# A change to a kernel

A Trainium2 kernel in raw Bass. Each change is traced through the code before it is run; then its result is given, and at the end why.

## The inputs

The reference program's inputs, by name, type and shape:

~~~text
L0_attn_x: float32 [16, 512, 128]
L0_attn_Wq: float32 [128, 128]
L0_attn_Wk: float32 [32, 128]
L0_attn_Wv: float32 [32, 128]
L0_attn_Wo: float32 [128, 128]
L0_attn_q_gain: float32 [16]
L0_attn_pair_mix: float32 [8, 2, 2]
L0_ffn_router_w: float32 [8, 128]
L0_ffn_w_gate: float32 [8, 256, 128]
L0_ffn_w_up: float32 [8, 256, 128]
L0_ffn_w_down: float32 [8, 128, 256]
~~~

## The kernel

This version passes the check below. Parts that the changes do not touch are left out, as marked.

~~~python
from contextlib import ExitStack
import concourse.bass as bass
import numpy as np
from concourse import mybir
F32 = mybir.dt.float32
F32R = mybir.dt.float32r
BF16 = mybir.dt.bfloat16
I32 = mybir.dt.int32
U32 = mybir.dt.uint32
ALU = mybir.AluOpType
ACT = mybir.ActivationFunctionType
AX = mybir.AxisListType
P = 128
SEQS, SEQ = 16, 512
DIM, HEADS, KV, HD = 128, 16, 4, 8
J = HEADS // KV
WIN = 32
CH = P // WIN
TPS = SEQ // P
NT = SEQS * TPS
TOK = SEQS * SEQ
QF, KF = HEADS * HD, KV * HD
RF = QF + KF
HF = RF // 2
PF = 3 * HF + KF
TX = 3 * P
# ... lines 27 to 49 stand in the diff
    t = tile(s, lag)
    return t // TPS if t is not None and t % TPS == TPS - 1 else None
def upto(s, lag):
    return min(max(s - lag + 1, 0), NT)
def batches(s):
# ... lines 55 to 60 stand in the diff
    eng.sem_inc(passed, 1)
def wait(eng, sem, value):
    if value > 0:
        eng.wait_ge(sem, value)
def run(eng, chain):
    count = [0]
    def link(ins):
        count[0] += 1
        ins.then_inc(chain, 1)
        eng.wait_ge(chain, count[0])
    return link
def kernel_body(nc, x, w_proj, rope, gain, wo_self, wo_pair, mix_self, mix_pair, w_router,
                w_gu, w_dn, ident_in, oneblk_in, eyes_in, masks_in, selg_in, tri_in, region_in, cells_in, out):
    xs_dram = nc.dram_tensor("expert_in", (BASE * P, DIM), F32, kind="Internal").ap()
    ys_dram = nc.dram_tensor("expert_out", (NB * P, DIM), F32, kind="Internal").ap()
# ... lines 76 to 79 left out
    with ExitStack() as ctx:
        def sb(name, shape, dt=F32):
            return ctx.enter_context(nc.sbuf_tensor(name, shape, dt))
        def sem(name):
            return ctx.enter_context(nc.semaphore(name))
# ... lines 85 to 93 left out
        ident = sb("ident", [P, P])
# ... lines 95 to 98 left out
        region = sb("region", [P, EXP])
        cells = sb("cells", [P, 2 * CELLS + 2 + EXP + 2 * NB])
        zero = sb("zero", [P, DIM])
# ... lines 102 to 124 left out
        both = sb("both", [P, 2, TPS + 1, EXP], BF16)
        rk, prod = sb("rk", [P, TPS, EXP]), sb("prod", [P, 2, TPS, EXP])
        slot_r = sb("slot_r", [P, 4, TPS * 2], U32)
# ... lines 128 to 143 stand in the diff
        xb, xbT = sb("xb", [P, U, DIM]), sb("xbT", [P, 4, P])
        sil, h, hT = sb("sil", [P, 2, FF]), sb("h", [P, 4, FF]), sb("hT", [P, 4, FF])
        yb = sb("yb", [P, U, DIM])
        ga = sb("ga", [P, 8, 2, DIM])
        acc, oo = sb("acc", [P, 2, DIM]), sb("oo", [P, 4, DIM])
        chb = ctx.enter_context(nc.psum_tensor("chb", [P, CH, 512], F32))
        pp, pv, tp, pm = (ctx.enter_context(nc.psum_tensor(n, [P, 512], F32))
# ... lines 151 to 156 stand in the diff
        rt_chain, tb_chain = sem("rt_chain"), sem("tb_chain")
        rec_ok, acc_ok = sem("rec_ok"), sem("acc_ok")
        ln1_stats, rstd1, nb1_ok, act_ln = sem("ln1_stats"), sem("rstd1"), sem("nb1_ok"), sem("act_ln")
        ln2_stats, rstd2, nb2_ok = sem("ln2_stats"), sem("rstd2"), sem("nb2_ok")
        xh_ok, batch_done, xyT_ok, proj_done = sem("xh_ok"), sem("batch_done"), sem("xyT_ok"), sem("proj_done")
        v_ok, t12_ok, ss_ok, rms_ok = sem("v_ok"), sem("t12_ok"), sem("ss_ok"), sem("rms_ok")
        t3_ok, t4_ok, tr_ok = sem("t3_ok"), sem("t4_ok"), sem("tr_ok")
        kp_in = [sem(f"kprev_in{n}") for n in range(8)]
        scores_done, max_ok, tm_done, stm_ok = sem("scores_done"), sem("max_ok"), sem("tm_done"), sem("stm_ok")
        exp_ok, pv_done, nd_ok, y_ok = sem("exp_ok"), sem("pv_done"), sem("nd_ok"), sem("y_ok")
        wo_done, x2_ok, xn2_ok, lg_done = sem("wo_done"), sem("x2_ok"), sem("xn2_ok"), sem("lg_done")
        lg_read, dd_ok, ee_ok, both_ok = sem("lg_read"), sem("dd_ok"), sem("ee_ok"), sem("both_ok")
        rank_done, rank_read, slot_ok = sem("rank_done"), sem("rank_read"), sem("slot_ok")
        scat = [sem(f"scattered{n}") for n in range(4)]
        cols_ok, colsT_done, tabs_ok, tail_ok, tail_in = (sem(n) for n in (
            "cols_ok", "colsT_done", "tabs_ok", "tail_ok", "tail_in"))
        xb_in = [sem(f"xb_in{n}") for n in range(U)]
        yb_out = [sem(f"yb_out{n}") for n in range(4)]
        bt_done, xbT_ok, gu_done, sil_ok, h_ok = (sem(n) for n in ("bt_done", "xbT_ok", "gu_done", "sil_ok", "h_ok"))
        ht_done, hT_ok, dn_done, yb_ok = sem("ht_done"), sem("hT_ok"), sem("dn_done"), sem("yb_ok")
# ... lines 177 to 183 stand in the diff
                     (region, region_in), (cells, cells_in))
        CONSTS = len(constants) * 16
# ... lines 186 to 189 left out
        def _(sp):
# ... lines 191 to 193 left out
            def step(s):
                q = group(s, 1)
                if q is not None and q + 4 < SEQS:
                    sp.wait_ge(ln1_stats, (TPS + 1) * (q + 1))
                    load_x(q + 4)
                q = group(s, L_XT + 1)
                if q is not None:
                    sp.wait_ge(v_ok, (q + 1) * TPS)
                    sp.dma_start(v_dram[q * SEQ:(q + 1) * SEQ, :].rearrange("(t p) f -> p t f", p=P),
                                 vtok[:, q % 2 * TPS:(q % 2 + 1) * TPS, :]).then_inc(v_saved, 16)
                t = tile(s, L_TR)
                if t is not None:
                    r = t % 8
                    sp.wait_ge(tr_ok, t + 1)
                    sp.dma_start(qk[WIN:P, r, 2 * P:3 * P], qk[0:P - WIN, r, P:2 * P]).then_inc(kp_in[r], 16)
                    if t % TPS:
                        sp.dma_start(qk[0:WIN, r, 2 * P:3 * P], qk[P - WIN:P, r - 1, P:2 * P]).then_inc(kp_in[r], 16)
                q = group(s, L_XT + 2)
                if q is not None:
                    sp.wait_ge(v_saved, (q + 1) * 16)
                    wait(sp, pv_done, (q - 1) * TPS)
                    src = v_dram[q * SEQ:(q + 1) * SEQ, :].rearrange("(t c k) f -> k t c f", c=CH, k=WIN)
                    for g in range(KV):
                        sp.dma_start(vext[g * WIN:(g + 1) * WIN, q % 2 * TPS:(q % 2 + 1) * TPS, :,
                                          g * HD:(g + 1) * HD],
                                     src[:, :, :, g * HD:(g + 1) * HD]).then_inc(v_in, 16)
            for q in range(4):
                load_x(q)
            sp.wait_ge(zero_ok, 1)
            for n in range(SPARE):
# ... lines 224 to 241 stand in the diff
                        at = pair[0] & BASE - 1
                    else:
                        at = (pair[0] >> BASE.bit_length() - 1) & BASE - 1
                    wait(sp, bt_done, b - U + 1)
                    sp.dma_start(xb[:, b % U, :], xs_rows[bass.ds(at, 1), :, :].rearrange("o p d -> (o p) d"))\
                      .then_inc(xb_in[b % U], 16)
                b = block_at(s, B_STORE)
                if b is not None and b % 2:
                    k = b % U - 1
                    sp.wait_ge(yb_ok, b + 1)
                    sp.dma_start(ys_dram[(b - 1) * P:(b + 1) * P, :].rearrange("(n p) d -> p n d", p=P),
                                 yb[:, k:k + 2, :]).then_inc(yb_out[k // 2], 16)
            def store_out(k):
                sp.wait_ge(comb_ok, k + 2)
                par = k % 4 // 2
# ... lines 257 to 262 stand in the diff
                if u == 6 and i >= 0 and s < NB:
                    store_out(i * TPS)
            for k in range((NB // U - C_FIRST) * TPS, NT, 2):
                store_out(k)
            for n in range(2):
                sp.wait_ge(stored[n], NT // 4 * 16)
        @block.scalar
        def _(act):
# ... lines 271 to 284 left out
            def step(s):
# ... lines 286 to 342 left out
                q = group(s, L_RT + 3)
                if q is not None:
                    act.wait_ge(dd_ok, q + 1)
# ... lines 346 to 352 stand in the diff
                if b is not None:
                    act.wait_ge(gu_done, b + 1)
# ... lines 355 to 357 left out
                if b is not None:
                    act.wait_ge(ht_done, b + 1)
                    wait(act, dn_done, b - 3)
                    nc.scalar.copy(hT[:, b % 4, :], chb[:, 2 + b % 2, 0:FF]).then_inc(hT_ok, 1)
                b = block_at(s, B_BT)
# ... lines 363 to 381 stand in the diff
                    last = nc.tensor.transpose(tp[:, 0:P], xh[:, tx % 4, :], ident[:, :])
                if ty is not None:
                    pe.wait_ge(y_ok, ty + 1)
                    last = nc.tensor.transpose(tp[:, P:2 * P], y[:, ty % 2, :], ident[:, :])
                if t2 is not None:
                    pe.wait_ge(xn2_ok, t2 + 1)
                    last = nc.tensor.transpose(tp[:, 2 * P:TX], xn2[:, t2 % 16, :], ident[:, :])
                if last is not None:
                    last.then_inc(batch_done, 1)
# ... lines 391 to 422 left out
            def attend(s):
# ... lines 424 to 445 left out
                if b is not None:
# ... lines 447 to 450 left out
                    for half in range(2):
                        for c in range(CH):
                            last = nc.tensor.matmul(chb[:, c, (2 + half) * P:(3 + half) * P],
                                                    qk[rows[c], b % 8, (1 + half) * P:(2 + half) * P],
# ... lines 455 to 462 stand in the diff
                if batches(s) > batches(s - 1):
                    pe.wait_ge(xyT_ok, batches(s))
                t = tile(s, L_XT)
                if t is not None:
                    wait(pe, t12_ok, t)
                    nc.tensor.matmul(pp[:, 0:PF], xyT[:, s % 2, 0:P], wp[:, :], start=True, stop=True)\
                      .then_inc(proj_done, 1)
                wait(pe, x2_ok, upto(s - 1, L_TY))
                wait(pe, lg_read, upto(s - 1, L_RT) // TPS)
                wait(pe, rank_read, upto(s - 1, L_RANK) // TPS)
                t = tile(s, L_RT)
                if t is not None:
                    v = t % TPS
                    nc.tensor.matmul(pm[:, LG + v * EXP:LG + (v + 1) * EXP], xyT[:, s % 2, 2 * P:TX], wr[:, :],
                                     start=True, stop=True).then_inc(lg_done, 1)
                q = group(s, L_RANK)
                if q is not None:
                    rank(q)
                t = tile(s, L_TY)
                if t is not None:
                    nc.tensor.matmul(pm[:, 0:DIM], xyT[:, s % 2, P:2 * P], wo[:, :], start=True, stop=True)\
                      .then_inc(wo_done, 1)
                t = tile(s, L_MAX)
                if t is not None:
                    pe.wait_ge(max_ok, 2 * t + 2)
                    nc.tensor.transpose(tp[:, TX:TX + P], mx[:, t % 4, :, :].rearrange("p c n -> p (c n)"),
# ... lines 489 to 501 stand in the diff
                return word[b // U] >> b % U * (EXP - 1).bit_length() & EXP - 1
            def slot(s):
                b = block_at(s, B_GU)
                if b is not None:
                    e = expert(b)
                    pe.wait_ge(xbT_ok, b + 1)
# ... lines 508 to 513 stand in the diff
                if b is not None:
                    pe.wait_ge(h_ok, b + 1)
                    wait(pe, hT_ok, b - 1)
                    for k in range(2):
                        last = nc.tensor.transpose(chb[:, 2 + b % 2, k * P:(k + 1) * P],
                                                   h[:, b % 4, k * P:(k + 1) * P], ident[:, :])
                    last.then_inc(ht_done, 1)
# ... lines 521 to 528 stand in the diff
                    pe.wait_ge(hT_ok, b + 1)
                    wait(pe, yb_ok, b - 1)
                    for k in range(2):
                        last = nc.tensor.matmul(dn_ps[b % 2][:, 0:DIM], hT[:, b % 4, k * P:(k + 1) * P],
# ... lines 533 to 542 stand in the diff
            dve.wait_ge(c_attn, CONSTS)
            for u in range(TPS):
                for n in range(2):
                    q_part = tab[:, u, n, :].rearrange("p (a x) -> p a x", a=2)[:, :, 0:QF // 2]
                    nc.vector.tensor_tensor(q_part, q_part, gn[:, :, :], ALU.mult)
            nc.vector.tensor_copy(base[:, 0, :], region[:, :]).then_inc(c_mem, 1)
            nc.vector.tensor_scalar(wor[:, :], wop[:, :], mixp[:, 0:1], None, ALU.mult).then_inc(wor_ok, 1)
            dve.wait_ge(wor_ok, 1)
            nc.vector.scalar_tensor_tensor(out=wo[:, :], in0=wos[:, :], scalar=mixs[:, 0:1], in1=wor[:, :],
                                           op0=ALU.mult, op1=ALU.add).then_inc(c_mem, 1)
            first_slot = cells[:, 0:CELLS]
# ... lines 554 to 560 stand in the diff
            def chosen(q, n):
                dve.wait_ge(rt_chain, q * RT_OPS + n)
            def copy_logits(q):
                dve.wait_ge(lg_done, (q + 1) * TPS)
                wait(dve, rt_chain, q * RT_OPS)
# ... lines 566 to 620 left out
            def kept_sums(q):
                chosen(q, 14)
                nc.vector.tensor_reduce(sums[:, :, :], keep[:, :, :, :], AX.X, ALU.add).then_inc(rt_chain, 1)
            def weights(q):
                chosen(q, 16)
                nc.vector.reciprocal(w12[:, q * TPS:(q + 1) * TPS, :].rearrange("p v k -> p k v"), sums[:, :, :])\
                  .then_inc(rt_chain, 1)
# ... lines 628 to 636 stand in the diff
                nc.vector.tensor_tensor(prod[:, :, :, :], oh[:, q % 2, :, :, :],
                                        rk[:, :, :].unsqueeze(1).to_broadcast([P, 2, TPS, EXP]), ALU.mult)\
                  .then_inc(rt_chain, 1)
            def slots(q):
                chosen(q, 15)
                nc.vector.tensor_reduce(slot_all[:, q, :].rearrange("p (v k) -> p k v", k=2), prod[:, :, :, :],
                                        AX.X, ALU.add).then_inc(rt_chain, 1)
# ... lines 644 to 662 left out
            def step(s):
# ... lines 664 to 782 left out
                if t is not None:
                    wait(dve, ln2_stats, t // TPS * (TPS + 1))
                    dve.wait_ge(x2_ok, t + 1)
                    apart(dve, passed)
# ... lines 787 to 856 stand in the diff
                    dve.wait_ge(sil_ok, b + 1)
                    wait(dve, ht_done, b - 3)
                    nc.vector.tensor_tensor(h[:, b % 4, :], sil[:, b % 2, :], chb[:, b % 2, FF:2 * FF],
                                            ALU.mult).then_inc(h_ok, 1)
# ... lines 861 to 865 left out
            def combine(k):
                m, r = k // 8, k % 8
                dve.wait_ge(gath[r], (m + 1) * 32)
                wait(dve, comb_ok, k - 1)
                nc.vector.scalar_tensor_tensor(out=acc[:, r % 2, :], in0=ga[:, r, 0, :], scalar=w12[:, k, 0:1],
                                               in1=xa[:, k, :], op0=ALU.mult, op1=ALU.add).then_inc(acc_ok, 1)
                dve.wait_ge(acc_ok, k + 1)
                wait(dve, stored[r % 4 // 2], (m * 2 + r // 4) * 16)
                nc.vector.scalar_tensor_tensor(out=oo[:, r % 4, :], in0=ga[:, r, 1, :], scalar=w12[:, k, 1:2],
# ... lines 875 to 881 stand in the diff
            for k in range(done, NT):
                combine(k)
        @block.gpsimd
        def _(pool):
            nc.gpsimd.memset(vext[:, :, :, :], 0.0).then_inc(c_mem, 1)
            nc.gpsimd.memset(qk[0:WIN, :, 2 * P:3 * P], 0.0).then_inc(c_mem, 1)
            def scatter(t, k):
                q, v = t // TPS, t % TPS
                nc.gpsimd.indirect_dma_start(
                    xs_dram, bass.IndirectOffsetOnAxis(ap=slot_r[:, q % 4, 2 * v + k:2 * v + k + 1], axis=0),
                    xn2[:, t % 16, :], None).then_inc(scat[q % 4], 16)
            def step(s):
                out_t = tile(s, L_SCAT)
                t = tile(s, L_RMS)
                if t is not None:
# ... lines 897 to 902 stand in the diff
                    scatter(out_t, 0)
                if t is not None:
                    pool.wait_ge(t3_ok, t + 1)
                    pool.wait_ge(rms_ok, t + 1)
                    wait(pool, tr_ok, t - 3)
                    src = t3[:, r, :].rearrange("p (a h d) -> p a h d", a=2, d=HD // 2)
                    nc.gpsimd.tensor_tensor(
                        tq[:, r, 0:QF].rearrange("p (h a d) -> p a h d", a=2, d=HD // 2), src[:, :, 0:HEADS, :],
                        rr[:, r, 0:HEADS].unsqueeze(1).unsqueeze(3).to_broadcast([P, 2, HEADS, HD // 2]), ALU.mult)
                    nc.gpsimd.tensor_tensor(
                        tq[:, r, QF:].rearrange("p (g z) -> p g z", g=KV)[:, :, 0:HD]
                        .rearrange("p g (a d) -> p a g d", a=2), src[:, :, HEADS:, :],
                        rr[:, r, HEADS:].unsqueeze(1).unsqueeze(3).to_broadcast([P, 2, KV, HD // 2]), ALU.mult)\
                      .then_inc(t4_ok, 1)
                if out_t is not None:
                    scatter(out_t, 1)
# ... lines 919 to 948 stand in the diff
    qrow = np.array([h * HD + d for h in heads for d in range(HD)])
    half = [np.array([h * HD + n * HD // 2 + d for h in heads for d in range(HD // 2)]) for n in range(2)]
    khalf = [np.array([g * HD + n * HD // 2 + d for g in range(KV) for d in range(HD // 2)]) for n in range(2)]
    partner = np.array([(h ^ 1) * HD + d for h in heads for d in range(HD)])
# ... lines 953 to 955 left out
    low, high = (np.concatenate([wq[half[n]], wk[khalf[n]]]) for n in range(2))
# ... lines 957 to 968 left out
def _constants():
# ... lines 970 to 977 left out
    own = np.arange(KF) // HD
    q, k = np.arange(WIN)[:, None], np.arange(WIN)[None, :]
    cur, old, none = np.where(k <= q, 0, NEG), np.where(k > q, 0, NEG), np.full((WIN, WIN), NEG)
    forms = []
    for prev_s, prev_t in ((old, old.T), (none, old.T), (old, none)):
        forms.append(np.concatenate([np.tile(m, (1, 4)) for m in (cur, prev_s, cur.T, prev_t)], 1))
    selg = np.zeros((CH, WIN, KV, WIN))
    for g in range(KV):
        selg[:, g, g] = 1
# ... lines 987 to 993 stand in the diff
    return {
        "rope": rope.reshape(TPS, P, 2, RF).transpose(1, 0, 2, 3),
        "ident_in": np.eye(P, dtype=f),
        "oneblk_in": np.repeat(np.repeat(np.eye(KV), WIN, 0), HD, 1).astype(f),
        "eyes_in": np.tile(np.eye(WIN), (CH, 4)).astype(bfloat16),
        "masks_in": np.tile(np.stack(forms, 1), (CH, 1, 1)).astype(bfloat16),
# ... lines 1000 to 1019 left out
~~~

## The check

Each version is built for the chip and then run in the instruction-level simulator with its race detector on. The run must end, and the outputs must be finite and agree with the reference within bounds. A version can fail by a data race, a semaphore race, a deadlock, NaN or inf, wrong values, a read of memory that it has not written, or a refusal by the build. The simulator fills memory that was never written with NaN and refuses most reads of bytes that still belong to an earlier tile. The race detector takes semaphore waits and drains, with what follows from them, as order. Queue order serves between TensorE's matmuls and transposes, except in the row-tile case below; on another engine it does not order a compute instruction's write after an earlier compute instruction's read, whatever the distance. It also counts as data races, when nothing orders them, two engines on one PSUM bank and 32-partition quadrant, reads included; two matmuls from different row tiles of one tiling mode into one bank and quadrant; and two Pool instructions in which different Q7 cores both read or both write the same 16 partitions, the cores being counted from each operand's start partition. A wait on an engine's compute instruction covers its earlier compute instructions. Most reads of SBUF or PSUM bytes last written under another tensor's name are refused, padding included.

## Change 1, to the kernel above

~~~diff
--- before.py
+++ after.py
@@ -27,23 +27,31 @@
 EXP, FF = 8, 256
 CAP = TOK + P
 SLACK = EXP * (P - 1) // P
-NB = 2 * NT + SLACK + 1
+SPLIT = 12
+PARTS = ((0, SPLIT), (SPLIT, SEQS))
+NBS = tuple(2 * TPS * (q1 - q0) + SLACK + 1 for q0, q1 in PARTS)
+NBA, NB = NBS[0], sum(NBS)
 JITTER = 2.0 * 0.01
 RT_OPS = 18
 SPARE = 8
 ROWS = EXP * CAP + SPARE * P
 BASE = 1024
 CELLS = SEQS * EXP
+MOST = SPLIT * EXP
+PAD = 64
 U = 8
 RMS_EPS, LN_EPS = 1e-6, 1e-5
 NEG = -1.7e38
-assert NB % U == 0 and KF == WIN and QF == P
+assert NBA % U == 0 and NB % U == 0 and NBA <= P and MOST <= 2 * PAD and KF == WIN and QF == P
 (L_XH, L_XT, L_RMS, L_TR, L_S, L_MAX, L_ST, L_EXP, L_PV) = (5, 6, 7, 8, 9, 10, 11, 12, 13)
 (L_TY, L_XN2, L_TX2, L_RT, L_RANK, L_SCAT) = (14, 19, 20, 20, 23, 27)
 STEPS = NT + L_SCAT
 (B_LOAD, B_BT, B_GU, B_HT, B_DN, B_STORE) = (0, 3, 5, 6, 7, 8)
-C_FIRST = 4
+C_FIRST = 5
 MEM = 8
+S_MOE = NT + L_PV
+QUICK = 6
+T_STEP, T_SLOT, T_COLS = 71, 22, 44
 def tile(s, lag):
     return s - lag if 0 <= s - lag < NT else None
 def group(s, lag):
@@ -55,6 +63,11 @@
     return min(max(s - L_XT + 1, 0), NT + L_TX2 - L_XT)
 def scores(s):
     return min(max(s - L_S + 1, 0), NT + L_ST - L_S)
+def drain_at(i):
+    k = i if i <= QUICK else QUICK + (i - QUICK) // 2 if (i - QUICK) % 2 == 0 else None
+    return S_MOE + k if k is not None and S_MOE + k < STEPS else None
+def last_step(i):
+    return max(d for d in map(drain_at, range(i + 1)) if d is not None)
 def block_at(s, lag):
     return s - lag if 0 <= s - lag < NB else None
 def apart(eng, passed):
@@ -128,16 +141,16 @@
         slot_all = sb("slot_all", [P, SEQS, TPS * 2])
         w12 = sb("w12", [P, NT, 2])
         base = sb("base", [P, SEQS + 1, EXP])
-        cnt, cnt_i, cb = sb("cnt", [P, CELLS]), sb("cnt_i", [P, CELLS], I32), sb("cb", [P, CELLS])
-        start, nblk = sb("start", [P, CELLS]), sb("nblk", [P, CELLS])
-        cum, low = ([sb(f"{name}{n}", [P, CELLS]) for n in range(2)] for name in ("cum", "low"))
+        cnt, cnt_i, cb = sb("cnt", [P, EXP + MOST]), sb("cnt_i", [P, MOST], I32), sb("cb", [P, EXP + CELLS])
+        scan = sb("scan", [P, 5, PAD + MOST])
+        aligned, begin = sb("aligned", [P, EXP]), sb("begin", [P, MOST])
         limits, shifts = sb("limits", [P, SEQS, 2 * EXP]), sb("shifts", [P, SEQS, 2 * EXP])
         jumps = sb("jumps", [P, SEQS, 2 * EXP])
         past = sb("past", [P, SEQS, 2 * TPS, 2 * EXP])
         row_all = sb("row_all", [P, NT, 2], U32)
-        off, delta = sb("off", [P, CELLS + 1]), sb("delta", [P, CELLS])
-        ind, cols = sb("ind", [P, 4, CELLS]), sb("cols", [P, 4])
-        tabs, tail = sb("tabs", [1, NB // 2], I32), sb("tail", [1, EXP], I32)
+        off, delta = sb("off", [P, MOST + 1]), sb("delta", [P, MOST])
+        ind, cols = sb("ind", [P, 2, MOST]), sb("cols", [P, 2])
+        tabs, tail = sb("tabs", [1, NB // 2], I32), sb("tail", [1, 2, EXP], I32)
         pairs, pair_sum = sb("pairs", [1, NB // 2, 2]), sb("pair_sum", [1, NB // 2])
         digits, packed = sb("digits", [1, NB // U, U]), sb("packed", [1, NB // U], I32)
         summed = sb("summed", [1, NB // U])
@@ -151,6 +164,7 @@
                           for n in ("pp", "pv", "tp", "pm"))
         LG, PREF, TOT = P, P + TPS * EXP, P + 2 * TPS * EXP
         c_attn, c_moe, c_mem, c_zero = (sem(n) for n in ("const_attn", "const_moe", "const_mem", "const_zero"))
+        pads_ok, aligned_ok = sem("pads_ok"), sem("aligned_ok")
         passed, zero_ok, wor_ok = sem("passed"), sem("zero_ok"), sem("wor_ok")
         x_in = [sem(f"x_in{n}") for n in range(4)]
         v_saved, v_in = sem("v_saved"), sem("v_in")
@@ -177,7 +191,7 @@
         limits_ok, row_chain, comb_ok = sem("limits_ok"), sem("row_chain"), sem("comb_ok")
         gath = [sem(f"gathered{n}") for n in range(2 * TPS)]
         stored = [sem(f"stored{n}") for n in range(2)]
-        bt_ps, dn_ps = (tp, pm), (pp, pv)
+        dn_ps, cols_ps = (pp, pv), (pp, pm)
         constants = ((ident, ident_in), (wp, w_proj), (tab, rope), (gn, gain), (wos, wo_self),
                      (wop, wo_pair), (mixs, mix_self), (mixp, mix_pair), (wr, w_router),
                      (oneblk, oneblk_in), (eyes, eyes_in), (masks, masks_in), (selg, selg_in), (tri, tri_in),
@@ -224,18 +238,24 @@
                 sp.dma_start(xs_dram[EXP * CAP + n * P:EXP * CAP + (n + 1) * P, :], zero[:, :]).then_inc(c_zero, 16)
             for s in range(STEPS):
                 step(s)
+            def clear_tail(part, e):
+                at = sp.value_load(tail[0:1, part, e:e + 1], min_val=0, max_val=EXP * CAP)
+                sp.dma_start(xs_dram[bass.ds(at, P), :], zero[:, :]).then_inc(tail_in, 16)
+            def dispatched(part):
+                sp.wait_ge(tail_in, (part + 1) * EXP * 16)
+                for n in range(4):
+                    sp.wait_ge(scat[n], PARTS[part][1] // 4 * TPS * 2 * 16)
+                sp.wait_ge(tabs_ok, part + 1)
             sp.wait_ge(tail_ok, 1)
             for e in range(EXP):
-                at = sp.value_load(tail[0:1, e:e + 1], min_val=0, max_val=EXP * CAP)
-                sp.dma_start(xs_dram[bass.ds(at, P), :], zero[:, :]).then_inc(tail_in, 16)
-            sp.wait_ge(tail_in, EXP * 16)
+                clear_tail(0, e)
             sp.wait_ge(c_zero, SPARE * 16)
-            for n in range(4):
-                sp.wait_ge(scat[n], NT // 4 * 2 * 16)
-            sp.wait_ge(tabs_ok, 1)
+            dispatched(0)
             pair = [None]
             def slot(s):
                 b = block_at(s, B_LOAD)
+                if b == NBA:
+                    dispatched(1)
                 if b is not None:
                     if b % 2 == 0:
                         pair[0] = sp.value_load(tabs[0:1, b // 2:b // 2 + 1], min_val=0, max_val=BASE * BASE - 1)
@@ -257,6 +277,10 @@
                 sp.dma_start(out_v[:, k:k + 2, :], oo[:, 2 * par:2 * par + 2, :]).then_inc(stored[par], 16)
             for s in range(NB + B_STORE):
                 slot(s)
+                if s == T_COLS - EXP:
+                    sp.wait_ge(tail_ok, 2)
+                if T_COLS - EXP <= s < T_COLS:
+                    clear_tail(1, s - (T_COLS - EXP))
                 i, u = s // U - C_FIRST, s % U
                 if u == 2 and i >= 1:
                     store_out((i - 1) * TPS + 2)
@@ -346,7 +370,7 @@
                     nc.scalar.activation(ee[:, :, :, :], dd[:, :, :, :], ACT.Exp).then_inc(ee_ok, 1)
             act.wait_ge(c_attn, CONSTS)
             nc.scalar.copy(selr[:, :], selg[:, :]).then_inc(c_mem, 1)
-            for s in range(STEPS):
+            for s in range(S_MOE):
                 step(s)
             def slot(s):
                 b = block_at(s, B_GU)
@@ -363,19 +387,27 @@
                 if b is not None:
                     act.wait_ge(bt_done, b + 1)
                     wait(act, gu_done, b - 3)
-                    nc.scalar.copy(xbT[:, b % 4, :], bt_ps[b % 2][:, 0:P]).then_inc(xbT_ok, 1)
-            act.preload_act_table_set("silu_and_others")
+                    nc.scalar.copy(xbT[:, b % 4, :], tp[:, 0:P]).then_inc(xbT_ok, 1)
             for s in range(NB + B_STORE):
+                d = drain_at(s)
+                if d is not None:
+                    last = group(d, L_RT + 3) == SEQS - 1
+                    if last:
+                        act.preload_act_table_set("natural_log_exp_and_others")
+                    step(d)
+                    if last or s == B_GU:
+                        act.preload_act_table_set("silu_and_others")
                 slot(s)
         @block.tensor
         def _(pe):
             pe.wait_ge(c_attn, CONSTS)
             pe.wait_ge(c_mem, MEM)
-            def transposes(s):
+            def transposes(s, turned):
                 tx, ty, t2 = tile(s, L_XT), tile(s, L_TY), tile(s, L_TX2)
                 last = None
                 if batches(s) > batches(s - 1):
                     wait(pe, xyT_ok, batches(s - 1))
+                    wait(pe, xbT_ok, turned)
                     wait(pe, stm_ok, upto(s - 1, L_MAX))
                 if tx is not None:
                     pe.wait_ge(xh_ok, tx + 1)
@@ -455,8 +487,8 @@
                                                     qk[rows[c], b % 8, 0:P],
                                                     start=False, stop=(half == 1), skip_group_check=True)
                 last.then_inc(scores_done, 1)
-            def step(s):
-                transposes(s)
+            def step(s, turned=0):
+                transposes(s, turned)
                 t = tile(s, L_PV)
                 if t is not None:
                     weigh_values(t)
@@ -489,13 +521,18 @@
                                         ident[:, :]).then_inc(tm_done, 1)
                 if scores(s) > scores(s - 1):
                     attend(s)
-            for s in range(STEPS):
+            def turn_columns(part):
+                pe.wait_ge(cols_ok, part + 1)
+                for n in range(2):
+                    last = nc.tensor.transpose(cols_ps[part][0:1, n * P:(n + 1) * P], cols[:, n:n + 1], ident[:, :])
+                last.then_inc(colsT_done, 1)
+            for s in range(S_MOE):
+                if s == S_MOE - 1:
+                    pe.wait_ge(v_ok, NT)
+                    pe.wait_ge(t12_ok, NT)
+                    turn_columns(0)
                 step(s)
-            pe.wait_ge(cols_ok, 1)
-            for n in range(4):
-                last = nc.tensor.transpose(pm[0:1, n * P:(n + 1) * P], cols[:, n:n + 1], ident[:, :])
-            last.then_inc(colsT_done, 1)
-            pe.wait_ge(tabs_ok, 1)
+            pe.wait_ge(nd_ok, NT)
             pe.wait_ge(c_moe, 32)
             word = {}
             def expert(b):
@@ -508,6 +545,10 @@
                     wait(pe, h_ok, b - 1)
                     nc.tensor.matmul(chb[:, b % 2, :], xbT[:, b % 4, :], wgu[:, e, :],
                                      start=True, stop=True).then_inc(gu_done, 1)
+                if s == NBA:
+                    pe.wait_ge(tabs_ok, 2)
+                if s == 3:
+                    pe.wait_ge(tabs_ok, 1)
                 if s % U == 3 and s < NB:
                     word[s // U] = pe.value_load(packed[0:1, s // U:s // U + 1], min_val=0, max_val=EXP ** U - 1)
                 b = block_at(s, B_HT)
@@ -521,8 +562,9 @@
                 b = block_at(s, B_BT)
                 if b is not None:
                     pe.wait_ge(xb_in[b % U], (b // U + 1) * 16)
-                    wait(pe, xbT_ok, b - 1)
-                    nc.tensor.transpose(bt_ps[b % 2][:, 0:P], xb[:, b % U, :], ident[:, :]).then_inc(bt_done, 1)
+                    wait(pe, xbT_ok, b)
+                    pe.wait_ge(xyT_ok, batches(last_step(s)))
+                    nc.tensor.transpose(tp[:, 0:P], xb[:, b % U, :], ident[:, :]).then_inc(bt_done, 1)
                 b = block_at(s, B_DN)
                 if b is not None:
                     e = expert(b)
@@ -533,10 +575,18 @@
                                                 wdn[:, e, k, :], start=(k == 0), stop=(k == 1))
                     last.then_inc(dn_done, 1)
             for s in range(NB + B_STORE):
+                d = drain_at(s)
+                if d is not None:
+                    step(d, min(max(s - B_BT, 0), NB))
+                if s == T_COLS:
+                    turn_columns(1)
                 slot(s)
         @block.vector
         def _(dve):
             nc.vector.memset(zero[:, :], 0.0).then_inc(zero_ok, 1)
+            nc.vector.memset(scan[:, :, 0:PAD], 0.0).then_inc(pads_ok, 1)
+            nc.vector.memset(cnt[:, 0:EXP], 0.0).then_inc(pads_ok, 1)
+            nc.vector.memset(cb[:, 0:EXP], 0.0).then_inc(pads_ok, 1)
             nc.vector.memset(tq[:, :, :], 0.0).then_inc(c_mem, 1)
             nc.vector.memset(mx[:, :, :, :], 0.0).then_inc(c_mem, 1)
             nc.vector.memset(both[:, :, :, :], 0.0).then_inc(c_mem, 1)
@@ -554,7 +604,7 @@
             step_expert = cells[:, CELLS:2 * CELLS]
             block_no = cells[:, 2 * CELLS:2 * CELLS + 2]
             powers = cells[0:1, 2 * CELLS + 2 + EXP:2 * CELLS + 2 + EXP + NB]
-            pair_base = cells[0:1, 2 * CELLS + 2 + EXP + NB:]
+            pair_base = cells[0:1, 2 * CELLS + 2 + EXP + NB:2 * CELLS + 2 + EXP + 2 * NB]
             order = cells[:, 2 * CELLS + 2:2 * CELLS + 2 + EXP].unsqueeze(1).to_broadcast([P, TPS, EXP])
             def over_experts(a):
                 return a.unsqueeze(2).to_broadcast([P, TPS, EXP])
@@ -628,9 +678,13 @@
             def ranks(q):
                 dve.wait_ge(rank_done, q + 1)
                 wait(dve, rank_read, q)
-                nc.vector.tensor_tensor(base[:, q + 1, :], base[:, q, :], pm[:, TOT:TOT + EXP], ALU.add)
+                before = base[:, q, :]
+                if q == SPLIT:
+                    dve.wait_ge(aligned_ok, 1)
+                    before = aligned[:, :]
+                nc.vector.tensor_tensor(base[:, q + 1, :], before, pm[:, TOT:TOT + EXP], ALU.add)
                 nc.vector.tensor_tensor(rk[:, :, :], pm[:, PREF:TOT].rearrange("p (v e) -> p v e", v=TPS),
-                                        base[:, q, :].unsqueeze(1).to_broadcast([P, TPS, EXP]), ALU.add)\
+                                        before.unsqueeze(1).to_broadcast([P, TPS, EXP]), ALU.add)\
                   .then_inc(rank_read, 1)
             def own_ranks(q):
                 dve.wait_ge(rank_read, q + 1)
@@ -787,70 +841,144 @@
                     nc.vector.bn_stats(st2[:, t % TPS, :], xa[:, t, :]).then_inc(ln2_stats, 1)
                     if t % TPS == TPS - 1:
                         aggregate(t // TPS, st2, mv2, ln2_stats)
-            for s in range(STEPS):
+            chain = [0]
+            def counted(ins):
+                chain[0] += 1
+                ins.then_inc(tb_chain, 1)
+            def settled():
+                dve.wait_ge(tb_chain, chain[0])
+            def running(a, to, shift, op, n):
+                while shift < n:
+                    b = to[0]
+                    to[:] = to[1:] + [b]
+                    settled()
+                    counted(nc.vector.tensor_tensor(scan[:, b, PAD:PAD + n], scan[:, a, PAD:PAD + n],
+                                                    scan[:, a, PAD - shift:PAD - shift + n], op))
+                    a, shift = b, 2 * shift
+                    yield
+            def places(part):
+                q0, q1 = PARTS[part]
+                c0, c1 = q0 * EXP, q1 * EXP
+                n = c1 - c0
+                first, own, old = first_slot[:, c0:c1], cb[:, EXP + c0:EXP + c1], cb[:, c0:c1]
+                dve.wait_ge(pads_ok, 3)
+                dve.wait_ge(rank_read, q1)
+                nc.vector.tensor_copy(tail[0:1, part, :], base[0:1, q1, :]).then_inc(tail_ok, 1)
+                counted(nc.vector.tensor_tensor(cnt[:, EXP:EXP + n], base[:, q0 + 1:q1 + 1, :]
+                                                .rearrange("p g e -> p (g e)"), first, ALU.subtract))
+                yield
+                settled()
+                counted(nc.vector.tensor_scalar(cnt_i[:, 0:n], cnt[:, EXP:EXP + n], float(P - 1), None, ALU.add))
+                yield
+                settled()
+                counted(nc.vector.tensor_scalar(cnt_i[:, 0:n], cnt_i[:, 0:n], P.bit_length() - 1, None,
+                                                ALU.arith_shift_right))
+                yield
+                settled()
+                counted(nc.vector.tensor_copy(own, cnt_i[:, 0:n]))
+                yield
+                settled()
+                if part == 0:
+                    nc.vector.scalar_tensor_tensor(out=aligned[:, :], in0=cb[:, MOST:MOST + EXP], scalar=float(P),
+                                                   in1=region[:, :], op0=ALU.mult, op1=ALU.add).then_inc(aligned_ok, 1)
+                counted(nc.vector.tensor_tensor(scan[:, 0, PAD:PAD + n], own, old, ALU.subtract))
+                yield
+                sums_at = [1, 2]
+                yield from running(0, sums_at, 1, ALU.add, n)
+                ends = scan[:, sums_at[-1], PAD:PAD + n]
+                if part:
+                    settled()
+                    counted(nc.vector.tensor_scalar(ends, ends, float(NBA), None, ALU.add))
+                    yield
+                settled()
+                nc.vector.tensor_scalar(off[:, n:n + 1], ends[:, n - 1:n], -float(P), float(EXP * CAP),
+                                        ALU.mult, ALU.add)
+                counted(nc.vector.tensor_tensor(cnt[:, EXP:EXP + n], own, ends, ALU.subtract))
+                yield
+                settled()
+                counted(nc.vector.scalar_tensor_tensor(out=off[:, 0:n], in0=cnt[:, EXP:EXP + n], scalar=float(P),
+                                                       in1=first, op0=ALU.mult, op1=ALU.add))
+                yield
+                settled()
+                counted(nc.vector.tensor_tensor(delta[:, 0:n], off[:, 1:n + 1], off[:, 0:n], ALU.subtract))
+                yield
+                settled()
+                for k, d in enumerate((delta[:, 0:n], step_expert[:, c0:c1])):
+                    last = nc.vector.scalar_tensor_tensor(out=ind[:, k, 0:n], in0=ends,
+                                                          scalar=block_no[:, part:part + 1], in1=d,
+                                                          op0=ALU.is_le, op1=ALU.mult)
+                counted(last)
+                yield
+                settled()
+                counted(nc.vector.tensor_reduce(cols[:, :], ind[:, :, 0:n], AX.X, ALU.add))
+                yield
+                settled()
+                counted(nc.vector.tensor_tensor(cols[:, 0:1], cols[:, 0:1], off[:, 0:1], ALU.add))
+                yield
+                settled()
+                nc.vector.scalar_tensor_tensor(out=cols[:, 0:1], in0=block_no[:, part:part + 1], scalar=float(P),
+                                               in1=cols[:, 0:1], op0=ALU.mult, op1=ALU.add).then_inc(cols_ok, 1)
+                counted(nc.vector.scalar_tensor_tensor(out=begin[:, 0:n], in0=old, scalar=float(P), in1=first,
+                                                       op0=ALU.mult, op1=ALU.add))
+                yield
+                counted(nc.vector.scalar_tensor_tensor(out=scan[:, 3, PAD:PAD + n],
+                                                       in0=scan[:, 0, PAD - EXP:PAD - EXP + n], scalar=0.0,
+                                                       in1=cnt[:, 0:n], op0=ALU.is_gt, op1=ALU.mult))
+                yield
+                least_at[part] = [4, 3]
+                yield from running(3, least_at[part], EXP, ALU.min, n)
+            least_at = {}
+            def tables(part):
+                q0, q1 = PARTS[part]
+                c0, c1 = q0 * EXP, q1 * EXP
+                n, nb, b0 = c1 - c0, NBS[part], part * NBA
+                first, least = first_slot[:, c0:c1], scan[:, least_at[part][-1], PAD:PAD + n]
+                two, word = slice(b0 // 2, (b0 + nb) // 2), slice(b0 // U, (b0 + nb) // U)
+                dve.wait_ge(colsT_done, part + 1)
+                settled()
+                nc.vector.scalar_tensor_tensor(out=pairs[0:1, two, :].rearrange("p i u -> p (i u)"),
+                                               in0=cols_ps[part][0:1, 0:nb], scalar=1.0 / P,
+                                               in1=pair_base[:, b0:b0 + nb], op0=ALU.mult, op1=ALU.mult)
+                counted(nc.vector.tensor_tensor(digits[0:1, word, :].rearrange("p i u -> p (i u)"),
+                                                cols_ps[part][0:1, P:P + nb], powers[:, b0:b0 + nb], ALU.mult))
+                yield
+                settled()
+                nc.vector.tensor_reduce(pair_sum[0:1, two], pairs[0:1, two, :], AX.X, ALU.add)
+                counted(nc.vector.tensor_reduce(summed[0:1, word], digits[0:1, word, :], AX.X, ALU.add))
+                yield
+                settled()
+                nc.vector.tensor_copy(tabs[0:1, two], pair_sum[0:1, two])
+                nc.vector.tensor_copy(packed[0:1, word], summed[0:1, word]).then_inc(tabs_ok, 1)
+                yield
+                limits_v, shifts_v = (a[:, q0:q1, :].rearrange("p g (e n) -> p (g e) n", n=2) for a in (limits, shifts))
+                nc.vector.tensor_copy(limits_v[:, :, 0], first)
+                counted(nc.vector.tensor_copy(limits_v[:, :, 1], begin[:, 0:n]))
+                yield
+                nc.vector.scalar_tensor_tensor(out=shifts_v[:, :, 0], in0=least, scalar=float(P), in1=first,
+                                               op0=ALU.mult, op1=ALU.add)
+                counted(nc.vector.tensor_copy(shifts_v[:, :, 1], off[:, 0:n]))
+                yield
+                settled()
+                dve.wait_ge(rt_chain, q1 * RT_OPS)
+                for g in range(q0, q1, TPS):
+                    wide = [P, TPS, 2 * TPS, 2 * EXP]
+                    nc.vector.tensor_tensor(past[:, g:g + TPS, :, :],
+                                            slot_all[:, g:g + TPS, :].unsqueeze(3).to_broadcast(wide),
+                                            limits[:, g:g + TPS, :].unsqueeze(2).to_broadcast(wide), ALU.is_ge)
+                    yield
+                nc.vector.tensor_copy(jumps[:, q0:q1, 0], shifts[:, q0:q1, 0])
+                nc.vector.tensor_tensor(jumps[:, q0:q1, 1:], shifts[:, q0:q1, 1:], shifts[:, q0:q1, 0:2 * EXP - 1],
+                                        ALU.subtract).then_inc(limits_ok, 1)
+            def some(work, count):
+                for _ in range(count):
+                    next(work, None)
+            work = places(0)
+            for s in range(S_MOE):
                 step(s)
-            dve.wait_ge(rt_chain, SEQS * RT_OPS)
-            link = run(dve, tb_chain)
-            nc.vector.tensor_copy(tail[0:1, :], base[0:1, SEQS, :]).then_inc(tail_ok, 1)
-            link(nc.vector.tensor_tensor(cnt[:, :], base[:, 1:, :].rearrange("p g e -> p (g e)"), first_slot,
-                                         ALU.subtract))
-            link(nc.vector.tensor_scalar(cnt_i[:, :], cnt[:, :], float(P - 1), None, ALU.add))
-            link(nc.vector.tensor_scalar(cnt_i[:, :], cnt_i[:, :], P.bit_length() - 1, None, ALU.arith_shift_right))
-            link(nc.vector.tensor_copy(cb[:, :], cnt_i[:, :]))
-            nc.vector.memset(start[:, 0:EXP], 0.0)
-            link(nc.vector.tensor_copy(start[:, EXP:CELLS], cb[:, 0:CELLS - EXP]))
-            link(nc.vector.tensor_tensor(nblk[:, :], cb[:, :], start[:, :], ALU.subtract))
-            def running(a, to, unit, op):
-                shift, turn = unit, 0
-                while shift < CELLS:
-                    b = to[turn % 2]
-                    nc.vector.tensor_copy(b[:, 0:shift], a[:, 0:shift])
-                    link(nc.vector.tensor_tensor(b[:, shift:CELLS], a[:, shift:CELLS], a[:, 0:CELLS - shift], op))
-                    a, shift, turn = b, 2 * shift, turn + 1
-                return a
-            ends = running(nblk, cum, 1, ALU.add)
-            link(nc.vector.tensor_tensor(cnt[:, :], cb[:, :], ends[:, :], ALU.subtract))
-            nc.vector.tensor_scalar(off[:, CELLS:CELLS + 1], ends[:, CELLS - 1:CELLS], -float(P), float(EXP * CAP),
-                                    ALU.mult, ALU.add)
-            link(nc.vector.scalar_tensor_tensor(out=off[:, 0:CELLS], in0=cnt[:, :], scalar=float(P), in1=first_slot,
-                                                op0=ALU.mult, op1=ALU.add))
-            link(nc.vector.tensor_tensor(delta[:, :], off[:, 1:CELLS + 1], off[:, 0:CELLS], ALU.subtract))
-            for n in range(2):
-                for k, d in enumerate((delta[:, :], step_expert)):
-                    last = nc.vector.scalar_tensor_tensor(out=ind[:, 2 * k + n, :], in0=ends[:, :],
-                                                          scalar=block_no[:, n:n + 1], in1=d,
-                                                          op0=ALU.is_le, op1=ALU.mult)
-            link(last)
-            link(nc.vector.tensor_reduce(cols[:, :], ind[:, :, :], AX.X, ALU.add))
-            nc.vector.scalar_tensor_tensor(out=cols[:, 0:2], in0=block_no, scalar=float(P), in1=cols[:, 0:2],
-                                           op0=ALU.mult, op1=ALU.add).then_inc(cols_ok, 1)
-            link(nc.vector.scalar_tensor_tensor(out=start[:, :], in0=start[:, :], scalar=float(P), in1=first_slot,
-                                                op0=ALU.mult, op1=ALU.add))
-            nc.vector.memset(low[0][:, 0:EXP], 0.0)
-            link(nc.vector.scalar_tensor_tensor(out=low[0][:, EXP:CELLS], in0=nblk[:, 0:CELLS - EXP], scalar=0.0,
-                                                in1=cnt[:, 0:CELLS - EXP], op0=ALU.is_gt, op1=ALU.mult))
-            least = running(low[0], (low[1], low[0]), EXP, ALU.min)
-            dve.wait_ge(colsT_done, 1)
-            link(nc.vector.scalar_tensor_tensor(out=pairs[0:1, :, :].rearrange("p i u -> p (i u)"), in0=pm[0:1, 0:NB],
-                                                scalar=1.0 / P, in1=pair_base, op0=ALU.mult, op1=ALU.mult))
-            link(nc.vector.tensor_reduce(pair_sum[0:1, :], pairs[0:1, :, :], AX.X, ALU.add))
-            nc.vector.tensor_copy(tabs[0:1, :], pair_sum[0:1, :])
-            link(nc.vector.tensor_tensor(digits[0:1, :, :].rearrange("p i u -> p (i u)"), pm[0:1, 2 * P:2 * P + NB],
-                                         powers, ALU.mult))
-            link(nc.vector.tensor_reduce(summed[0:1, :], digits[0:1, :, :], AX.X, ALU.add))
-            nc.vector.tensor_copy(packed[0:1, :], summed[0:1, :]).then_inc(tabs_ok, 1)
-            limits_v, shifts_v = (a[:, :, :].rearrange("p g (e n) -> p (g e) n", n=2) for a in (limits, shifts))
-            nc.vector.tensor_copy(limits_v[:, :, 0], first_slot)
-            nc.vector.tensor_copy(limits_v[:, :, 1], start[:, :])
-            nc.vector.scalar_tensor_tensor(out=shifts_v[:, :, 0], in0=least[:, :], scalar=float(P), in1=first_slot,
-                                           op0=ALU.mult, op1=ALU.add)
-            link(nc.vector.tensor_copy(shifts_v[:, :, 1], off[:, 0:CELLS]))
-            wide = [P, SEQS, 2 * TPS, 2 * EXP]
-            nc.vector.tensor_tensor(past[:, :, :, :], slot_all[:, :, :].unsqueeze(3).to_broadcast(wide),
-                                    limits[:, :, :].unsqueeze(2).to_broadcast(wide), ALU.is_ge)
-            nc.vector.tensor_copy(jumps[:, :, 0], shifts[:, :, 0])
-            nc.vector.tensor_tensor(jumps[:, :, 1:], shifts[:, :, 1:], shifts[:, :, 0:2 * EXP - 1], ALU.subtract)\
-              .then_inc(limits_ok, 1)
+                if T_STEP <= s < S_MOE - 1:
+                    some(work, 6 if s < S_MOE - 2 else SEQS * EXP)
+            work = tables(0)
+            some(work, 3)
             def slot(s):
                 b = block_at(s, B_GU)
                 if b is not None:
@@ -875,7 +1003,15 @@
                                                in1=acc[:, r % 2, :], op0=ALU.mult, op1=ALU.add).then_inc(comb_ok, 1)
             done = 0
             for s in range(NB + B_STORE):
+                d = drain_at(s)
+                if d is not None:
+                    step(d)
                 slot(s)
+                if s == T_SLOT:
+                    work = places(1)
+                if s == T_COLS + 1:
+                    work = tables(1)
+                some(work, 2)
                 if C_FIRST * U <= s < NB and s % 2:
                     combine(done)
                     done += 1
@@ -897,6 +1033,8 @@
                     r = t % 4
                     pool.wait_ge(t12_ok, t + 1)
                     nc.gpsimd.tensor_tensor(t3[:, r, :], t12[:, r, 0, :], t12[:, r, 1, :], ALU.add).then_inc(t3_ok, 1)
+                if out_t == SPLIT * TPS:
+                    pool.wait_ge(tail_in, EXP * 16)
                 if out_t is not None:
                     pool.wait_ge(slot_ok, out_t // TPS + 1)
                     apart(pool, passed)
@@ -919,30 +1057,36 @@
             pool.wait_ge(c_mem, MEM)
             for s in range(STEPS):
                 step(s)
-            pool.wait_ge(limits_ok, 1)
-            wide = [P, SEQS, 2 * TPS, 2 * EXP]
             link = run(pool, row_chain)
-            link(nc.gpsimd.tensor_tensor(past[:, :, :, :], past[:, :, :, :],
-                                         jumps[:, :, :].unsqueeze(2).to_broadcast(wide), ALU.mult))
-            half = EXP
-            while half:
-                link(nc.gpsimd.tensor_tensor(past[:, :, :, 0:half], past[:, :, :, 0:half],
-                                             past[:, :, :, half:2 * half], ALU.add))
-                half //= 2
-            link(nc.gpsimd.tensor_tensor(slot_all[:, :, :], slot_all[:, :, :], past[:, :, :, 0], ALU.subtract))
-            link(nc.gpsimd.tensor_copy(row_all[:, :, :].rearrange("p (q v) k -> p q (v k)", q=SEQS),
-                                       slot_all[:, :, :]))
-            for q in range(SEQS):
-                blocks = 2 * TPS * (q + 1) + SLACK + 1
-                for n in range(U // 2):
-                    pool.wait_ge(yb_out[n], blocks // U * 16)
-                wait(pool, comb_ok, (q - 1) * TPS)
-                for v in range(TPS):
-                    for j in range(2):
-                        nc.gpsimd.indirect_dma_start(
-                            ga[:, q % 2 * TPS + v, j, :], None, ys_dram[0:blocks * P, :],
-                            bass.IndirectOffsetOnAxis(ap=row_all[:, q * TPS + v, j:j + 1], axis=0))\
-                          .then_inc(gath[q % 2 * TPS + v], 16)
+            def rows(part):
+                q0, q1 = PARTS[part]
+                pool.wait_ge(limits_ok, part + 1)
+                part_past, part_slots = past[:, q0:q1, :, :], slot_all[:, q0:q1, :]
+                link(nc.gpsimd.tensor_tensor(part_past, part_past, jumps[:, q0:q1, :].unsqueeze(2)
+                                             .to_broadcast([P, q1 - q0, 2 * TPS, 2 * EXP]), ALU.mult))
+                half = EXP
+                while half:
+                    link(nc.gpsimd.tensor_tensor(part_past[:, :, :, 0:half], part_past[:, :, :, 0:half],
+                                                 part_past[:, :, :, half:2 * half], ALU.add))
+                    half //= 2
+                link(nc.gpsimd.tensor_tensor(part_slots, part_slots, part_past[:, :, :, 0], ALU.subtract))
+                link(nc.gpsimd.tensor_copy(row_all[:, q0 * TPS:q1 * TPS, :].rearrange("p (q v) k -> p q (v k)", q=q1 - q0),
+                                           part_slots))
+            for part, (q0, q1) in enumerate(PARTS):
+                rows(part)
+                for q in range(q0, q1):
+                    blocks = 2 * TPS * (q + 1) + (part + 1) * (SLACK + 1)
+                    for n in range(U // 2):
+                        pool.wait_ge(yb_out[n], blocks // U * 16)
+                    wait(pool, comb_ok, (q - 1) * TPS)
+                    for v in range(TPS):
+                        if v or part == 0:
+                            pool.wait_ge(yb_ok, min(2 * TPS * (q + 1) + 2 * (SLACK + 1) + 2 * v + 1, NB))
+                        for j in range(2):
+                            nc.gpsimd.indirect_dma_start(
+                                ga[:, q % 2 * TPS + v, j, :], None, ys_dram[0:blocks * P, :],
+                                bass.IndirectOffsetOnAxis(ap=row_all[:, q * TPS + v, j:j + 1], axis=0))\
+                              .then_inc(gath[q % 2 * TPS + v], 16)
     return nc
 def _layouts(a):
     heads = [g * J + j for j in range(J) for g in range(KV)]
@@ -987,7 +1131,7 @@
     cell_e = np.tile(np.arange(EXP), SEQS)
     step_e = np.append(cell_e[1:] - cell_e[:-1], 0)
     cells = np.concatenate([np.broadcast_to(cell_e * CAP, (P, CELLS)), np.broadcast_to(step_e, (P, CELLS)),
-                            np.arange(P)[:, None], P + np.arange(P)[:, None],
+                            np.arange(P)[:, None], NBA + np.arange(P)[:, None],
                             np.broadcast_to(EXP - np.arange(EXP), (P, EXP)),
                             np.broadcast_to(float(EXP) ** (np.arange(NB) % U), (P, NB)),
                             np.broadcast_to(float(BASE) ** (np.arange(NB) % 2), (P, NB))], 1)
~~~

### Trace

1. Hunks in order.
- Constants: NBS=(96+8, 32+8)=(104,40), NBA=104, NB=144, MOST=96, PAD=64, S_MOE=64+13=77, STEPS=91, C_FIRST=5.
- `drain_at`, `last_step`: steps 77..90 move into the slot loop.
- New buffers `scan`, `aligned`, `begin`; `cnt`, `cb`, `off`, `ind`, `cols`, `tail` reshaped.
- Semaphores `pads_ok`, `aligned_ok`; `cols_ps = (pp, pm)`; `bt_ps` replaced by `tp`.
- SP: `clear_tail`, `dispatched`, per part.
- ACT, PE, DVE: `step(d)` inside slot loops; new waits on `xbT_ok`, `xyT_ok`, `tabs_ok`, `nd_ok`.
- DVE: pad memsets, `ranks` at SPLIT, generators `places`, `tables`.
- Pool: `tail_in` wait, `rows(part)`, `yb_ok` pacing.
- Host: second `block_no` column.

2. Drain map. d=77+s for s=0..6; d=84..90 at s=8,10,...,20. `group(s,lag)` fires at s=lag+4q+3. Rank q: s=26+4q, so q=11 at 70, q=12 at 74, q=13,14,15 at 78,82,86. Scatter t=48 at step 75; t=63 at 90.

3. Generator counts. `places(0)` starts at step 71; `rank_read>=12` follows rank(11) at 70. Yields before the scan: 5, and the `aligned` write runs in the fifth `next`, at step 71, ahead of ranks(12). It waits `settled()` after the copy into `own` = cb[8:104]; it reads cb[96:104]. Step 75 gives 128 calls, so `cols_ok` 1 precedes PE step 76. `places(1)`: 5+5+1+6+1+1+2 = 21 yields plus the final call, 2 per slot from s=22, done by s=32, before s=44. `tables(1)` from s=45 needs 7 calls. `tables(0)`: 3 calls, then 2 per slot, finished by s=2, before `work` is replaced. Every generator completes.

4. Scan slots. n=96: shifts 1..64, seven rounds, `PAD - shift` reaches 0. b runs 1,2,1,2,1,2,1 and `to[-1]`=1, the last written. Min scan: shifts 8..64, b=4,3,4,3, `to[-1]`=3. Pads are 0; the min scan's first EXP entries are 0·0=0, so the zero pad equals the old copy. `pads_ok>=3` covers the reads. Part 1: `old`=cb[96:128], `own`=cb[104:136] within width 136; cnt[0:8] stays 0.

5. Offsets. The old `cols` omitted off[0], which was 0; part 1 has off[0] = first + P(cb−ends), now added. Part 1 counts start from `aligned`, so cb is cumulative and begin = old·P+first equals `aligned` at g=12. Unused blocks get row EXP·CAP + P(block − end): at least 96 of 104 and 32 of 40 used, so at most 8 spare blocks, SPARE=8. Gather `blocks` for q=11: 104; q=15: 144. Values agree.

6. Does the tail clear of part 0 overwrite part 1 rows? It zeroes P rows from base[12], which overlap rows from `aligned`. Pool waits `tail_in>=128` before scatter t=48; SP issues those clears after its last step wait (`pv_done` (q−1)·TPS, `tr_ok` 64 at step 71). Pool step 75 has no RMS work left, so no cycle. A last part-0 block ends at `aligned`, so loads do not meet part-1 scatters. The clear against part-0 scatters touches disjoint rows.

7. Can `dispatched(0)`'s wait be met by other increments? `scat[n] >= 12//4·4·2·16 = 384`. scat[0] receives q=0,4,8 (384) and then q=12. Both Pool's scatters of q=12 and SP's wait follow `tail_in>=128`; nothing orders q=12's increments after SP's wait. The Trainium skill, DMA: Bandwidth & Descriptors, states that with two DMAs in flight on one semaphore a later DMA's increments can fill the count. It is harmless only if q=8's DMAs are known complete before q=12's issue. `slot_r[:, q % 4]` is reused every four groups, so its writer needs a `scat` wait of 384 before `slot_ok` 13, which Pool waits on; that wait is in lines left out (644 to 662). For n=1..3, q=13..15 have the same reuse. The printed lines neither prove nor close it; the reuse makes a covering wait necessary in the passing kernel.

8. `tail_in` second batch: issued at SP slots 36..43, after SP's own wait for 128. Pool's wait for 128: Pool passes it before scatter 48, and `tail_ok` 2 comes from DVE slot 22; does DVE follow Pool's wait? SP waited scat counts of part 0 only. The chain needs DVE's `scat` wait or similar, and slot_r has no reuse after q=15. However the value 128 is reached in one way only: all first eight complete before SP issues more. The `>=` wait holds under any timing.

9. Tail clear of part 1 zeroes rows from base[16] on, disjoint from q=12..15 scatters. For an expert with no part-1 tokens it starts at `aligned`; still outside part-0 blocks. Bound: 8192+127+128 could pass CAP only with all tokens on one expert.

10. Bank `tp`. Block transpose b waits `xbT_ok>=b` (ACT copy done) and `xyT_ok>=batches(last_step(s))`. `transposes` waits `xbT_ok>=turned`=s−3, all copies of blocks transposed so far. Does the reader of the batch collide with ACT's copy? Batch at slot s follows copy s−4; transpose s−3 follows the batch's read; ACT copy follows `bt_done`. Serial. batches grows through step 83 (78), at s=6. ACT order: step(d) then slot(s), same as PE, no cycle. The `tm` reads of `tp` end at step 73, and `stm_ok` 64 is waited.

11. `pp`. turn_columns(0) waits `v_ok`, `t12_ok` 64. DVE `tables(0)` reads pp; the next PE write is dn b=0 at s=7, after `tabs_ok>=1` at s=3, which follows those reads by `settled()`. `pv`: dn b=1 after `nd_ok>=64`; PV t=63 is step 76, and its reader must be in DVE step ≤76. If it lags to 77, DVE reaches it after `some(work,3)`, which needs only colsT_done from step 76: no cycle.

12. `pm`. turn_columns(1) at s=44 waits `cols_ok` 2, signalled by DVE after ranks(15) and logit copies; readers are DVE's earlier instructions, covered. No later PE write to pm.

13. `chb`. gu b=0 at s=5 writes bank 0; ht at s=6 bank 2. Scores end at step 74 (scores cap 66); Exp t=63 at step 75, PV at 76 consumes it, `nd_ok` 64 follows PV, so ACT's reads are covered.

14. Same-engine hazards in `places`. `cnt[:, EXP:]` rewritten after settled scans. The `scan[:,3]` write has no `settled()`; for part 1 the earlier reader is `shifts_v` in tables(0), uncounted but covered by the counted copy after it and the later `settled()`. It reads cnt and scan[0], settled earlier. `ind`, `cols` in part 1: PE's read of cols covered by `colsT_done` 1. `cols[:,0:1]` final is uncounted, read by PE only. `tail` copy reads base[q1], covered by `rank_read`. First `cnt` write in part 1 has no `settled()`, but tables(0) settled past the last cnt read. `pair_sum`, `tabs` use disjoint slices. `past` waits `rt_chain>=q1·18`; in tables(0) at slot 1, 216 was reached at step 71.

15. Pacing deadlock? Pool gathers q wait `yb_ok >= 8(q+1)+16+2v+1`: q=0, v=0 needs 25, v=3 needs 31. combine(0) at s=41, combine(3) at s=47; yb 31 arrives near s=38. Per group both advance 8. Pool's `comb_ok>=(q−1)·4` is met 8 slots earlier. rows(1) waits `limits_ok` 2 at s≈48; combines in-loop reach k=51 (q=12, needs `yb_out` through block 120, yb 127) at s=143. SP's `store_out` timing shifts with C_FIRST. Pool's step 90 needs `slot_ok` 16 by DVE slot 20. SP loads need only part 0 until b=104. PE `tabs_ok` 2 at s=104 precedes word 13 at s=107. No cycle found.

16. ACT tables: silu loaded at s=5; the Exp for group 14 is at d=82 (s=5), before it; group 15 at d=86 reloads. Other ACT functions at d=83..85 sit in lines left out.

17. No printed line yields a certain fault. The riskiest new access is the shared `tp` bank, closed by `wait(pe, xbT_ok, turned)` and the `xyT_ok` wait; the riskiest count is `scat[n]>=384`, dependent on an unseen reuse wait. The forecast is a pass, with a semaphore or data race as the residual risk.

Verdict before the run: it passes the check (chance of passing: 57 in 100).

### Result

The version passed the check. It also gave the right result on a Trainium2 chip.

## Why change 1 passed

A near version failed with a data race:

~~~text
PsumBankConflict: PSUM bank conflict (core 0): DVE READ(pm) and the earlier PE WRITE(pm) both use PSUM bank 7, partitions 0-31, and nothing orders them: the earlier instruction is PE instruction #2759 and engine DVE is only synchronized with PE instructions through #2757.
Prior Instruction I-9751 :  PE Matmult out=[dt.float32@pm_set+384:[[512, 1], [1, 128]]] in=[dt.float32@ident_set:[[128, 128], [1, 128]], dt.float32@cols_set+1:[[2, 128], [1, 1]]] start_tensor_calc=True stop_tensor_calc=True is_transpose=True tile_size=(128, 32) tile_position=(0, 0)  update:S[colsT_done]++1
[cut]
~~~

From that version to this one (the hunks that bear on the fault; 6 others are left out):

~~~diff
--- before.py
+++ after.py
@@ -162,5 +164,4 @@
                           for n in ("pp", "pv", "tp", "pm"))
         LG, PREF, TOT = P, P + TPS * EXP, P + 2 * TPS * EXP
-        COLS, BT = 2 * P, 2 * P
         c_attn, c_moe, c_mem, c_zero = (sem(n) for n in ("const_attn", "const_moe", "const_mem", "const_zero"))
         pads_ok, aligned_ok = sem("pads_ok"), sem("aligned_ok")
@@ -191,5 +192,5 @@
         gath = [sem(f"gathered{n}") for n in range(2 * TPS)]
         stored = [sem(f"stored{n}") for n in range(2)]
-        bt_ps, dn_ps = (pp, pv), (pp, pv)
+        dn_ps, cols_ps = (pp, pv), (pp, pm)
         constants = ((ident, ident_in), (wp, w_proj), (tab, rope), (gn, gain), (wos, wo_self),
                      (wop, wo_pair), (mixs, mix_self), (mixp, mix_pair), (wr, w_router),
@@ -523,14 +525,13 @@
                 pe.wait_ge(cols_ok, part + 1)
                 for n in range(2):
-                    last = nc.tensor.transpose(pm[0:1, COLS + n * P:COLS + (n + 1) * P], cols[:, n:n + 1],
-                                               ident[:, :])
+                    last = nc.tensor.transpose(cols_ps[part][0:1, n * P:(n + 1) * P], cols[:, n:n + 1], ident[:, :])
                 last.then_inc(colsT_done, 1)
             for s in range(S_MOE):
                 if s == S_MOE - 1:
+                    pe.wait_ge(v_ok, NT)
+                    pe.wait_ge(t12_ok, NT)
                     turn_columns(0)
                 step(s)
             pe.wait_ge(nd_ok, NT)
-            pe.wait_ge(v_ok, NT)
-            pe.wait_ge(t12_ok, NT)
             pe.wait_ge(c_moe, 32)
             word = {}
@@ -936,8 +938,8 @@
                 settled()
                 nc.vector.scalar_tensor_tensor(out=pairs[0:1, two, :].rearrange("p i u -> p (i u)"),
-                                               in0=pm[0:1, COLS:COLS + nb], scalar=1.0 / P,
+                                               in0=cols_ps[part][0:1, 0:nb], scalar=1.0 / P,
                                                in1=pair_base[:, b0:b0 + nb], op0=ALU.mult, op1=ALU.mult)
                 counted(nc.vector.tensor_tensor(digits[0:1, word, :].rearrange("p i u -> p (i u)"),
-                                                pm[0:1, COLS + P:COLS + P + nb], powers[:, b0:b0 + nb], ALU.mult))
+                                                cols_ps[part][0:1, P:P + nb], powers[:, b0:b0 + nb], ALU.mult))
                 yield
                 settled()
~~~

The most fragile place is `turn_columns(0)`, which now runs before PE step 76, while attention is still draining. The deciding rule is in the check, the message and the Trainium skill, PSUM — Partial Sum Buffer: two engines on one bank and quadrant need an order, even at disjoint columns.

The near version wrote `pm[0:1, COLS + n * P:...]`. The message's write at `pm_set+384` from `cols_set+1`, updating `colsT_done`, is the n=1 transpose (256+128). Its only guard against DVE was `cols_ok >= 1`, which, by this version's pacing, is raised in the 19th call of `places(0)`, at DVE step 74. DVE reads `pm` after that. The message's printed part does not name the reader. It is likely the read of tile 61's `wo` result, the last PE work of step 75; that line is left out. PE's waits on `x2_ok` and `lg_read` come inside `step`, after the transposes.

This version sets `cols_ps = (pp, pm)`. Part 0 goes to `pp`, idle since the last projection, and `pe.wait_ge(v_ok, NT)` and `pe.wait_ge(t12_ok, NT)` now stand before the transposes. The next write to `pp`, block 0's down matmul at slot 7, follows `tabs_ok >= 1` at slot 3.

Part 1 still uses `pm`, safely: `cols_ok` 2 comes at slot 30, after DVE's last step at slot 20. In the original kernel `cols_ok` likewise followed all DVE steps.

The trace in hindsight. Steps 11 and 12 decided it: `pp` behind `v_ok` and `t12_ok`, `pm` behind `cols_ok` 2.

Step 9's bound is wrong: the sum 8192+127+128 cannot occur. If a token picks an expert at most once, part 0 gives an expert at most 6144 = 48·128 rows, so `aligned` is at most 6144 past `region`. Part 1 adds at most 2048, and the clear ends at most at 8192+128 = CAP = 8320, even with all tokens on one expert.

Step 3 tied `cols_ok` 1 to step 75's calls; it is raised at call 19, step 74, so its conclusion holds for another reason. `pm` was unsafe for part 0 because DVE goes on reading it after that signal, up to `ranks(15)`. Step 17 ranked `tp` riskiest, while the near version failed on the column transposes.

Steps 7, 11 (`nd_ok`) and 16 rested on left-out lines. The run raised no semaphore race on `scat[n] >= 384`, and the values were right, on the chip too, which settles those doubts for these inputs.

To carry over. When a PE write into PSUM is moved earlier, into a pipeline that is still running, find the step at which its guarding semaphore is really raised and list every later access to that bank and quadrant by another engine, read or write. Free columns in a busy bank are not enough.
